# A graph layer with neighbour means, projections, ReLU residual and row normalisation

A Trainium2 kernel in raw Bass, and a series of changes to it. Each change is traced through the code, then its result is given.

The fast path makes two passes, each run by `run_steps` as a software pipeline in which every engine works on tiles at fixed offsets from step `s`. Pass B (`step_b`) takes groups of 256 nodes: SP loads `X`, DVE and ACT normalise it, PE transposes it and multiplies it in high and low parts, and SP stores `out` together with the sums and row statistics. Pass A (`step_a`) takes pairs of 128-row windows of the `dense` edge list: Pool gathers rows by the indices in `IDX`, DVE builds the same-destination matrix `SEL`, PE sums and counts with it, and Pool scatters the finished rows. Most SBUF buffers have two or six slots, and counting semaphores order every hand-over between engines and DMAs. A second path, `general`, is partly left out.

## The inputs

The reference program's inputs, by name, type and shape:

~~~text
x: float32 [50000, 512]
src: int32 [62500]
dst: int32 [62500]
L0_gnn_W_l: float32 [512, 512]
L0_gnn_b_l: float32 [512]
L0_gnn_W_r: float32 [512, 512]
L0_gnn_gamma: float32 [512]
L0_gnn_beta: float32 [512]
~~~

## The kernel

This version passes the check below. Parts that the changes do not touch are left out, as marked.

~~~python
import concourse.bass as bass
from concourse import mybir
from contextlib import ExitStack
LANES = 128
PAIR = 2
UNROLL = 6
WINDOW = 128
STRIDE = 120
RUN = WINDOW - STRIDE + 1
FAR = 1 << 20
class Step:
    def __init__(self, at, total, reg=None):
        self.at, self.total, self.reg = at, total, reg
    def plus(self, k):
        return Step(self.at + k, self.total, self.reg)
    def exists(self):
        return self.reg is not None or 0 <= self.at < self.total
    def times(self, m, k):
        if self.reg is None:
            return m * self.at + k
        return self.reg * (m * UNROLL) + (m * self.at + k)
    def slot(self, n):
        return self.at % n
    def turn(self, n, m=1, k=0):
        if self.reg is None:
            return m * (self.at // n) + k
        return self.reg * (m * (UNROLL // n)) + (m * (self.at // n) + k)
def run_steps(eng, total, ahead, behind, body):
    loops = max(total - 1 - ahead - UNROLL, 0) // UNROLL
    for at in range(-ahead, UNROLL):
        body(Step(at, total))
    if loops:
        with eng.Fori(0, loops) as reg:
            for u in range(UNROLL):
                body(Step(UNROLL + u, total, reg))
    for at in range(UNROLL + UNROLL * loops, total + behind):
        body(Step(at, total))
def gnn_kernel(nc, x, src, dst, w_l, b_l, w_r, gamma, beta, out):
    f32, f32r, i32 = mybir.dt.float32, mybir.dt.float32r, mybir.dt.int32
    ALU, ACT, AX = mybir.AluOpType, mybir.ActivationFunctionType, mybir.AxisListType
    N, D = x.shape
    E = src.shape[0]
    KC = D // LANES
    EPS = 1e-5
    GROUP = PAIR * LANES
    NG = -(-N // GROUP)
    P = max(p for p in range(1, LANES + 1) if E % p == 0)
    C = E // P
    MORE = max(E - N, 0)
    NA = max(-(-MORE // (PAIR * STRIDE)), 1)
    ROWS = NA * PAIR * STRIDE + WINDOW
    BODIES = NG // UNROLL
    PER_BODY = -(-C // BODIES)
    QUOTA = [PER_BODY * (u + 1) // UNROLL - PER_BODY * u // UNROLL for u in range(UNROLL)]
    CPAD = PER_BODY * -(-NG // UNROLL)
    SUMW = D + 4
    NT = -(-N // LANES)
    SROWS = LANES * -(-(N + LANES) // LANES)
    STATW = D + 2
    assert C <= D
    dense = nc.dram_tensor("dense_edges", (ROWS, 3), i32, kind="Internal").ap()
    sums = nc.dram_tensor("pass_b_sums", (N, STATW), f32, kind="Internal").ap()
    table = nc.dram_tensor("sum_table", (SROWS, SUMW), f32, kind="Internal").ap()
    ctx = ExitStack()
    with ctx:
        def sb(name, shape, dt=f32):
            return ctx.enter_context(nc.sbuf_tensor(name, shape, dt))
        def sem(name):
            return ctx.enter_context(nc.semaphore(name))
# ... lines 70 to 75 left out
        X = sb("x_rows", [LANES, UNROLL, PAIR, D])
        G = sb("src_rows", [LANES, 2, PAIR, D])
        ZX = sb("z_rows", [LANES, 2, PAIR, D])
        ZG = sb("z_src", [LANES, 2, PAIR, D])
        XT = sb("z_T", [LANES, 2, PAIR, D])
        T = sb("sums", [LANES, UNROLL, PAIR, STATW])
        XH, XL = sb("z_T_hi", [LANES, 2, PAIR, D], f32r), sb("z_T_lo", [LANES, 2, PAIR, D], f32r)
        SH, SL = sb("mean_T_hi", [LANES, D], f32r), sb("mean_T_lo", [LANES, D], f32r)
        Y = sb("y_rows", [LANES, 2, PAIR, D])
        O = sb("out_rows", [LANES, 2, PAIR, D])
        SEL = sb("same_dst", [LANES, 2, PAIR, LANES])
        DB = sb("dst_wide", [LANES, 2, PAIR, LANES])
        def stats(name, slots=2):
            both = sb(name + "_rs_nm", [LANES, slots, PAIR, 2])
            return (sb(name + "_bn", [LANES, 2, PAIR, 6]), sb(name + "_mv", [LANES, 2, PAIR, 2]),
                    sb(name + "_sd", [LANES, 2, PAIR]), both[:, :, :, 0], both[:, :, :, 1], both, slots)
        xs, gs, ys = stats("xst", UNROLL), stats("gst"), stats("yst")
        IDX = sb("edge_idx", [LANES, UNROLL, PAIR, 3], i32)
        NID = sb("node_idx", [LANES, UNROLL, PAIR], i32)
        DCF = sb("dst_f", [LANES, UNROLL, PAIR])
        CNT, RC = sb("count", [LANES, 2, PAIR]), sb("rcount", [LANES, 2, PAIR])
# ... lines 97 to 99 left out
        def copy_of_list(i):
            return T[0:P, 2 + i // PAIR, i % PAIR, 0:C]
# ... lines 102 to 106 left out
        REC = sb("records", [P, CPAD, 4], i32)
        STG = sb("rec_stage", [P, UNROLL, max(QUOTA), 4], i32)
# ... lines 109 to 113 left out
        PT = [ctx.enter_context(nc.psum_tensor(f"pT{t}", [LANES, D], f32)) for t in range(PAIR)]
        PS = [ctx.enter_context(nc.psum_tensor(f"pS{t}", [LANES, D], f32)) for t in range(PAIR)]
        PL = [ctx.enter_context(nc.psum_tensor(f"pL{t}", [LANES, D], f32)) for t in range(PAIR)]
        PR = [ctx.enter_context(nc.psum_tensor(f"pR{t}", [LANES, D], f32)) for t in range(PAIR)]
        PZ = [PL, PR]
# ... lines 119 to 121 left out
        s_chain, s_viol, s_flagp, s_flag = sem("dve_setup_chain"), sem("violations"), sem("flag_psum"), sem("flag_set")
        s_passed = sem("waits_passed")
        s_tail, s_pool0 = sem("tail_written"), sem("pool_setup_chain")
        b_ld = [sem(f"b_x_in{i}") for i in range(UNROLL)]
# ... lines 126 to 132 left out
        b_sc = [sem(f"b_scattered{i}") for i in range(UNROLL)]
        a_idx = [sem(f"a_idx_in{i}") for i in range(UNROLL)]
        a_gx = [sem(f"a_x_gathered{i}") for i in range(UNROLL)]
        a_gg = [sem(f"a_src_gathered{i}") for i in range(UNROLL)]
        a_gt = [sem(f"a_sums_gathered{i}") for i in range(UNROLL)]
        a_st = [sem(f"a_out_scattered{i}") for i in range(2)]
        b_stat = sem("b_x_stats_kept")
        a_bn, a_var, a_sd, a_rs, a_nm = (sem("a_in_" + n) for n in ("bn", "var", "sd", "rs", "nm"))
        a_prep, a_D, a_sel, a_cnt, a_cnt1, a_rc = (
            sem("a_" + n) for n in ("dst_ready", "dst_psum", "same_dst", "count_psum", "count", "rcount"))
        a_zx, a_zg, a_U, a_hi, a_lo, a_z = (
            sem("a_" + n) for n in ("z_rows", "z_src", "diff_sum_T", "hi", "lo", "product"))
        a_t1, a_y, a_ybn, a_yvar, a_ysd, a_yrs, a_ynm, a_out = (
# ... lines 146 to 149 left out
        block = ctx.enter_context(nc.Block())
        def wide(ap, n):
            return ap.to_broadcast([ap.shape[0], n])
        def node_rows(dram, s):
            if s.reg is None:
                base = min(s.at * GROUP, N - GROUP)
                rows = dram[base:base + GROUP, :]
            else:
                rows = dram[bass.ds(s.times(GROUP, 0), GROUP), :]
            return rows.rearrange("(p t) d -> p t d", t=PAIR)
        def windows(s):
            def one(t):
                if s.reg is None:
                    b = s.at * PAIR * STRIDE + t * STRIDE
                    return dense[b:b + WINDOW, :]
                return dense[bass.ds(s.times(PAIR * STRIDE, t * STRIDE), WINDOW), :]
            return [one(t) for t in range(PAIR)]
        def b_done(eng):
            for i in range(2):
                eng.wait_ge(b_st[i], 16 * len(range(i, NG, 2)))
                eng.wait_ge(b_ts[i], 16 * len(range(i, NG, 2)))
        def scatters(i):
            return PER_BODY * (i // UNROLL) + sum(QUOTA[:i % UNROLL]) < C
        def wait_alone(eng, semaphore, value):
            eng.wait_ge(semaphore, value)
            eng.sem_inc(s_passed, 1)
# ... lines 176 to 182 left out
        EDGE_DVE, EDGE_ACT, EDGE_PE = 17, 2, 2
        T_DVE, T_ACT, T_PE = 16, 5, 2
        def CHUNK_DVE(k, n):
            return k * EDGE_DVE + n
        def CHUNK_ACT(k, n):
            return k * EDGE_ACT + n
        def CHUNK_PE(k, n):
            return k * EDGE_PE + n
        def TILE_DVE(i, n):
            return i * T_DVE + (C * EDGE_DVE + n)
        def TILE_ACT(i, n):
            return i * T_ACT + (C * EDGE_ACT + n)
        def TILE_PE(i, n):
            return i * T_PE + (C * EDGE_PE + n)
        @block.sync
        def _(sp):
# ... lines 199 to 217 left out
            def b_load(s):
                if s.plus(-UNROLL).exists():
                    sp.wait_ge(b_y, s.plus(-UNROLL).times(PAIR, PAIR))
                sp.dma_start(X[:, s.slot(UNROLL), :, :], node_rows(x, s)).then_inc(b_ld[s.slot(UNROLL)], 16)
            def b_store_sums(s):
                sp.wait_ge(b_t, s.times(PAIR, PAIR))
                sp.wait_ge(b_stat, s.times(1, 1))
                if s.at == NG - 1:
                    sp.wait_ge(b_ts[s.plus(-1).slot(2)], s.plus(-1).turn(2, 16, 16))
                sp.dma_start(node_rows(sums, s), T[:, s.slot(2), :, :]).then_inc(b_ts[s.slot(2)], 16)
            def b_store(s):
                sp.wait_ge(b_out, s.times(PAIR, PAIR))
                if s.at == NG - 1:
                    sp.wait_ge(b_st[s.plus(-1).slot(2)], s.plus(-1).turn(2, 16, 16))
                sp.dma_start(node_rows(out, s), O[:, s.slot(2), :, :]).then_inc(b_st[s.slot(2)], 16)
            def a_load(n):
                old = n.plus(-UNROLL)
                if old.exists():
                    sp.wait_ge(a_prep, old.times(1, 1))
                    for done in (a_gx, a_gg, a_gt):
                        wait_alone(sp, done[n.slot(UNROLL)], n.turn(UNROLL, 16 * PAIR))
                for t, rows in enumerate(windows(n)):
                    sp.dma_start(IDX[:, n.slot(UNROLL), t, :], rows).then_inc(a_idx[n.slot(UNROLL)], 16)
            def step_b(s):
                if s.plus(5).exists():
                    b_load(s.plus(5))
                if s.plus(-2).exists():
                    b_store(s.plus(-2))
                if s.exists():
                    b_store_sums(s)
                if s.at == NG - 2 and s.reg is None:
                    sp.wait_ge(s_tail, 16)
                    for u in range(UNROLL):
                        sp.wait_ge(b_sc[u], 16 * QUOTA[u] * len([i for i in range(u, NG, UNROLL) if scatters(i)]))
                    for n in range(min(5, NA)):
                        a_load(Step(n, NA))
            def step_a(s):
                n = s.plus(5)
                if n.exists() and (s.reg is not None or s.at >= 0):
                    a_load(n)
            def fast():
                sp.wait_ge(s_pool0, 2)
                sp.dma_start(dense[MORE:ROWS, :].rearrange("(a r) c -> a (r c)", a=1),
                             tail_rec[0:1, :]).then_inc(s_tail, 16)
                run_steps(sp, NG, 5, 2, step_b)
                run_steps(sp, NA, 5, 2, step_a)
                for i in range(2):
                    sp.wait_ge(a_st[i], 16 * PAIR * len(range(i, NA, 2)))
            def general():
                sp.wait_ge(s_setup, 1)
                sp.wait_ge(s_pool0, 2)
                zero = S2[:, :]
                with sp.Fori(0, SROWS // LANES) as i:
# ... lines 271 to 278 left out
                def tile(i, base):
                    sp.dma_start(X[:, 0, 0, :], x[base, :]).then_inc(g_in, 16)
                    sp.dma_start(S2[:, :], table[base, :]).then_inc(g_in, 16)
                    sp.wait_ge(g_act, TILE_ACT(i, 5))
                    sp.dma_start(out[base, :], O[:, 0, 0, :]).then_inc(g_st, 16)
                    wait_alone(sp, g_st, i * 16 + 16)
# ... lines 285 to 289 left out
        def _(pool):
# ... lines 291 to 297 left out
                               base=0, pattern=[[-1, LANES]], channel_multiplier=1)
            pool.iota(e_no[:, :], pattern=[[1, C]], base=0, channel_multiplier=C)
            pool.iota(IDX[:, 0, 0, 0:1], pattern=[[0, 1]], base=0, channel_multiplier=1).then_inc(s_const, 1)
            pool.memset(tail_rec[:, :], FAR)
            pool.memset(STG[:, :, :, :], 0).then_inc(s_pool0, 1)
            pool.memset(S2[:, :], 0.0).then_inc(s_pool0, 1)
            pool.wait_ge(s_viol, 2)
            pool.memset(T[:, 2:, :, :], 0.0).then_inc(s_pool0, 1)
            def b_scatter(s):
                q, u = QUOTA[s.slot(UNROLL)], s.slot(UNROLL)
                if not q or s.reg is None and not scatters(s.at):
                    return
                col = s.turn(UNROLL, PER_BODY, sum(QUOTA[:u]))
                if s.plus(-UNROLL).exists():
                    pool.wait_ge(b_sc[u], s.turn(UNROLL, 16 * q))
                cols = slice(col, col + q) if s.reg is None else bass.ds(col, q)
                pool.tensor_copy(STG[:, u, 0:q, :], REC[:, cols, :]).then_inc(b_stage, 1)
                wait_alone(pool, b_stage, s.times(1, 1))
                for j in range(q):
                    pool.indirect_dma_start(
                        out=dense[:, :], out_offset=bass.IndirectOffsetOnAxis(ap=STG[:, u, j, 3:4], axis=0),
                        in_=STG[:, u, j, 0:3], in_offset=None,
                        bounds_check=ROWS - 1, oob_is_err=False).then_inc(b_sc[u], 16)
            def step_b(s):
                if s.exists():
                    b_scatter(s)
                n = s.plus(1)
                if n.exists():
                    for t in range(PAIR):
                        pool.wait_ge(b_hi, n.times(PAIR, t + 1))
                        if s.plus(-1).exists():
                            pool.wait_ge(b_z, s.plus(-1).times(PAIR, t + 1))
                        pool.tensor_tensor(XL[:, n.slot(2), t, :], XT[:, n.slot(2), t, :],
                                           XH[:, n.slot(2), t, :].bitcast(f32), ALU.subtract).then_inc(b_lo, 1)
            def gather(to, rows, idx, done):
                pool.indirect_dma_start(out=to, out_offset=None, in_=rows,
                                        in_offset=bass.IndirectOffsetOnAxis(ap=idx, axis=0),
                                        bounds_check=N - 1, oob_is_err=False).then_inc(done, 16)
            def gather_rows(n):
                q = n.slot(UNROLL)
                pool.wait_ge(a_idx[q], n.turn(UNROLL, 16 * PAIR, 16 * PAIR))
                if n.plus(-UNROLL).exists():
                    wait_alone(pool, a_y, n.plus(-UNROLL).times(PAIR, PAIR))
                for t in range(PAIR):
                    gather(X[:, q, t, :], x[:, :], IDX[:, q, t, 1:2], a_gx[q])
            def gather_sources(n):
                q = n.slot(UNROLL)
                if n.plus(-2).exists():
                    wait_alone(pool, a_zg, n.plus(-2).times(PAIR, PAIR))
                for t in range(PAIR):
                    gather(G[:, n.slot(2), t, :], x[:, :], IDX[:, q, t, 0:1], a_gg[q])
            def gather_sums(n):
                q = n.slot(UNROLL)
                if n.plus(-UNROLL).exists():
                    wait_alone(pool, a_t1, n.plus(-UNROLL).times(PAIR, PAIR))
                for t in range(PAIR):
                    gather(T[:, q, t, :], sums[:, :], IDX[:, q, t, 1:2], a_gt[q])
            EARLY = min(2, NA)
            def step_a(s):
                n, y = s.plus(4), s.plus(-2)
                if n.exists() and (s.reg is not None or n.at >= EARLY):
                    gather_rows(n)
                    gather_sums(n)
                if y.exists():
                    for t in range(PAIR):
                        wait_alone(pool, a_out, y.times(PAIR, t + 1))
                        pool.indirect_dma_start(
                            out=out[:, :], out_offset=bass.IndirectOffsetOnAxis(ap=NID[:, y.slot(UNROLL), t:t + 1], axis=0),
                            in_=O[:, y.slot(2), t, :], in_offset=None,
                            bounds_check=N - 1, oob_is_err=False).then_inc(a_st[y.slot(2)], 16)
                if n.exists() and (s.reg is not None or n.at >= EARLY):
                    gather_sources(n)
            def fast():
                pool.wait_ge(s_setup, 1)
                run_steps(pool, NG, 5, 2, step_b)
                for n in range(EARLY):
                    wait_alone(pool, a_idx[n], 16 * PAIR)
                    gather_sources(Step(n, NA))
                wait_alone(pool, b_y, NG * PAIR)
                for n in range(EARLY):
                    gather_rows(Step(n, NA))
                b_done(pool)
                for n in range(EARLY):
                    gather_sums(Step(n, NA))
                run_steps(pool, NA, 5, 2, step_a)
# ... lines 383 to 394 left out
        def _(dve):
            v = nc.vector
            links = [0]
            def link(ins):
                links[0] += 1
                ins.then_inc(s_chain, 1)
                dve.wait_ge(s_chain, links[0])
# ... lines 402 to 435 left out
            dve.wait_ge(s_flagp, 1)
            v.tensor_copy(flag[:, :], PT[0][0:1, 0:1]).then_inc(s_flag, 1)
            dve.wait_ge(s_small, 48)
            for k in range(KC):
# ... lines 440 to 443 left out
            for w in range(2):
                for k in range(KC):
# ... lines 446 to 448 left out
                    v.tensor_scalar(scaled[w][:, k // PAIR, k % PAIR, :], bank[:, :], gcol[:, k:k + 1], None,
                                    ALU.mult).then_inc(s_wdone, 1)
            def flat(b):
                return b[:, :, :, :].rearrange("p a b d -> p (a b) d")
# ... lines 453 to 462 left out
            link(v.memset(G[:, :, :, :], 0.0))
            v.tensor_tensor(bias_s[:, :], bias_l[:, :], bias_r[:, :], ALU.add).then_inc(s_setup, 1)
            def reciprocal(st, s, sd_ready, done):
                wait_alone(dve, sd_ready, s.times(1, 1))
                return v.reciprocal(st[3][:, s.slot(st[6]), :], st[2][:, s.slot(2), :]).then_inc(done, 1)
            def minus_mean(st, s, rs_done, done):
                dve.wait_ge(rs_done, s.times(1, 1))
                v.scalar_tensor_tensor(out=st[4][:, s.slot(st[6]), :], in0=st[1][:, s.slot(2), :, 0], scalar=-1.0,
                                       in1=st[3][:, s.slot(st[6]), :], op0=ALU.mult, op1=ALU.mult).then_inc(done, 1)
            def y_stats(s, t, y_done, bn_done):
                dve.wait_ge(y_done, s.times(PAIR, t + 1))
                v.bn_stats(ys[0][:, s.slot(2), t, :], Y[:, s.slot(2), t, :]).then_inc(bn_done, 1)
            def y_aggr(s, t, bn_done, var_done):
                wait_alone(dve, bn_done, s.times(PAIR, t + 1))
                v.bn_aggr(ys[1][:, s.slot(2), t, :], ys[0][:, s.slot(2), t, :]).then_inc(var_done, 1)
            def step_b(s):
                n, e = s.plus(3), s.plus(-1)
                slot = s.slot(2)
                def total(t):
                    dve.wait_ge(b_z, s.times(PAIR, t + 1))
                    if s.plus(-2).exists() and t == 0:
                        dve.wait_ge(b_ts[slot], s.turn(2, 16))
                    v.tensor_tensor(T[:, slot, t, 0:D], PZ[slot][t][:, :], bias_s[:, :], ALU.add).then_inc(b_t, 1)
                def rectified(t):
                    if s.plus(-2).exists():
                        dve.wait_ge(b_out, s.plus(-2).times(PAIR, t + 1))
                    dve.wait_ge(b_t, s.times(PAIR, t + 1))
                    v.scalar_tensor_tensor(out=Y[:, slot, t, :], in0=T[:, slot, t, 0:D], scalar=0.0,
                                           in1=X[:, s.slot(UNROLL), t, :], op0=ALU.max, op1=ALU.add).then_inc(b_y, 1)
                def x_stats(t):
                    if t == 0:
                        dve.wait_ge(b_ld[n.slot(UNROLL)], n.turn(UNROLL, 16, 16))
                        if s.plus(1).exists():
                            dve.wait_ge(b_zn, s.plus(1).times(PAIR, PAIR))
                    v.bn_stats(xs[0][:, n.slot(2), t, :], X[:, n.slot(UNROLL), t, :]).then_inc(b_bn, 1)
                if s.exists():
                    total(0)
                if e.exists():
                    reciprocal(ys, e, b_ysd, b_yrs)
                if s.exists():
                    v.tensor_scalar(T[:, slot, :, D:STATW], xs[5][:, s.slot(UNROLL), :, :], -1.0, None,
                                    ALU.mult).then_inc(b_stat, 1)
                    rectified(0)
                if e.exists():
                    minus_mean(ys, e, b_yrs, b_ynm)
                if s.exists():
                    total(1)
                if n.exists():
                    x_stats(0)
                if s.exists():
                    rectified(1)
                if n.exists():
                    x_stats(1)
                if s.exists():
                    y_stats(s, 0, b_y, b_ybn)
                if n.exists():
                    for t in range(PAIR):
                        wait_alone(dve, b_bn, n.times(PAIR, t + 1))
                        v.bn_aggr(xs[1][:, n.slot(2), t, :], xs[0][:, n.slot(2), t, :]).then_inc(b_var, 1)
                if s.exists():
                    y_stats(s, 1, b_y, b_ybn)
                if n.exists():
                    reciprocal(xs, n, b_sd, b_rs)
                if s.exists():
                    y_aggr(s, 0, b_ybn, b_yvar)
                if n.exists():
                    minus_mean(xs, n, b_rs, b_nm)
                if s.exists():
                    y_aggr(s, 1, b_ybn, b_yvar)
            def step_a(s):
                e, m, n, g = s.plus(-1), s.plus(1), s.plus(2), s.plus(3)
                slot, q = s.slot(2), s.slot(UNROLL)
                def total(t):
                    if t == 0:
                        dve.wait_ge(a_gt[q], s.turn(UNROLL, 16 * PAIR, 16 * PAIR))
                        dve.wait_ge(a_rc, s.times(1, 1))
                    dve.wait_ge(a_z, s.times(PAIR, t + 1))
                    if s.plus(-2).exists():
                        dve.wait_ge(a_out, s.plus(-2).times(PAIR, t + 1))
                    v.scalar_tensor_tensor(out=Y[:, slot, t, :], in0=PZ[slot][t][:, :], scalar=RC[:, slot, t:t + 1],
                                           in1=T[:, q, t, 0:D], op0=ALU.mult, op1=ALU.add).then_inc(a_t1, 1)
                def rectified(t):
                    dve.wait_ge(a_t1, s.times(PAIR, t + 1))
                    v.scalar_tensor_tensor(out=Y[:, slot, t, :], in0=Y[:, slot, t, :], scalar=0.0,
                                           in1=X[:, q, t, :], op0=ALU.max, op1=ALU.add).then_inc(a_y, 1)
                def same_dst(t):
                    if s.exists():
                        dve.wait_ge(a_U, s.times(PAIR, PAIR))
                    dve.wait_ge(a_D, n.times(PAIR, t + 1))
                    v.tensor_scalar(SEL[:, n.slot(2), t, :], PT[t][:, 0:LANES], DCF[:, n.slot(UNROLL), t:t + 1],
                                    None, ALU.is_equal).then_inc(a_sel, 1)
                def dst_wide(t):
                    r = g.slot(UNROLL)
                    if t == 0:
                        if m.exists():
                            dve.wait_ge(a_D, m.times(PAIR, PAIR))
                        dve.wait_ge(a_idx[r], g.turn(UNROLL, 16 * PAIR, 16 * PAIR))
                    v.tensor_copy(DB[:, g.slot(2), t, :], wide(IDX[:, r, t, 1:2], LANES))
                    if t == PAIR - 1:
                        old = g.plus(-UNROLL)
                        if old.exists():
                            dve.wait_ge(a_st[old.slot(2)], old.turn(2, 16 * PAIR, 16 * PAIR))
                        v.tensor_copy(DCF[:, r, :], IDX[:, r, :, 1])
                        v.tensor_tensor(NID[:, r, :], IDX[:, r, :, 2], slot_far[:, :], ALU.add).then_inc(a_prep, 1)
                def low_part(t):
                    dve.wait_ge(a_hi, m.times(PAIR, t + 1))
                    if e.exists():
                        dve.wait_ge(a_z, e.times(PAIR, t + 1))
                    v.tensor_tensor(XL[:, m.slot(2), t, :], PS[t][:, :], XH[:, m.slot(2), t, :].bitcast(f32),
                                    ALU.subtract).then_inc(a_lo, 1)
                def source_stats(t):
                    if t == 0:
                        dve.wait_ge(a_gg[g.slot(UNROLL)], g.turn(UNROLL, 16 * PAIR, 16 * PAIR))
                        if m.exists():
                            dve.wait_ge(a_zg, m.times(PAIR, PAIR))
                    v.bn_stats(gs[0][:, g.slot(2), t, :], G[:, g.slot(2), t, :]).then_inc(a_bn, 1)
                def source_aggr(t):
                    wait_alone(dve, a_bn, g.times(PAIR, t + 1))
                    v.bn_aggr(gs[1][:, g.slot(2), t, :], gs[0][:, g.slot(2), t, :]).then_inc(a_var, 1)
                if s.exists():
                    total(0)
                if e.exists():
                    reciprocal(ys, e, a_ysd, a_yrs)
                if n.exists():
                    reciprocal(gs, n, a_sd, a_rs)
                if s.exists():
                    rectified(0)
                if e.exists():
                    minus_mean(ys, e, a_yrs, a_ynm)
                if n.exists():
                    minus_mean(gs, n, a_rs, a_nm)
                if g.exists():
                    dst_wide(0)
                if n.exists():
                    same_dst(0)
                if m.exists():
                    low_part(0)
                if s.exists():
                    total(1)
                if g.exists():
                    dst_wide(1)
                if n.exists():
                    same_dst(1)
                if m.exists():
                    low_part(1)
                if s.exists():
                    rectified(1)
                if m.exists():
                    dve.wait_ge(a_cnt, m.times(1, 1))
                    for t in range(PAIR):
                        count = v.tensor_scalar(CNT[:, m.slot(2), t:t + 1], PT[t][:, LANES:LANES + 1], 1.0, None,
                                                ALU.add)
                    count.then_inc(a_cnt1, 1)
                if g.exists():
                    source_stats(0)
                if m.exists():
                    dve.wait_ge(a_cnt1, m.times(1, 1))
                    v.reciprocal(RC[:, m.slot(2), :], CNT[:, m.slot(2), :]).then_inc(a_rc, 1)
                if s.exists():
                    y_stats(s, 0, a_y, a_ybn)
                if g.exists():
                    source_stats(1)
                    source_aggr(0)
                if s.exists():
                    y_stats(s, 1, a_y, a_ybn)
                if g.exists():
                    source_aggr(1)
                if s.exists():
                    y_aggr(s, 0, a_ybn, a_yvar)
                if s.exists():
                    y_aggr(s, 1, a_ybn, a_yvar)
            def fast():
                run_steps(dve, NG, 5, 2, step_b)
                dve.wait_ge(b_out, NG * PAIR)
                run_steps(dve, NA, 5, 2, step_a)
            def general():
                def count(at):
                    seen = [0]
                    def then(ins):
                        seen[0] += 1
                        ins.then_inc(g_dve, 1)
                        wait_alone(dve, g_dve, at(seen[0]))
# ... lines 645 to 707 left out
        def _(act):
            a = nc.scalar
            def sqrt(sd, mv, slot, eps, ready, value, done):
                act.wait_ge(ready, value)
                a.activation(sd[:, slot, :], mv[:, slot, :, 1], ACT.Sqrt, bias=eps[:, 0:1]).then_inc(done, 1)
            def normalized(to, rows, st, slot, t):
                return a.activation(to, rows, ACT.Identity, bias=st[4][:, slot, t:t + 1],
                                    scale=st[3][:, slot, t:t + 1])
            def step_b(s):
                m = s.plus(1)
                if m.exists():
                    for t in range(PAIR):
                        act.wait_ge(b_T, m.times(PAIR, t + 1))
                        if s.plus(-1).exists():
                            act.wait_ge(b_z, s.plus(-1).times(PAIR, t + 1))
                        a.activation(XT[:, m.slot(2), t, :], PT[t][:, :], ACT.Identity).then_inc(b_xt, 1)
                        a.activation(XH[:, m.slot(2), t, :], PT[t][:, :], ACT.Identity).then_inc(b_hi, 1)
                n, e, y = s.plus(2), s.plus(-1), s.plus(-2)
                if n.exists():
                    sqrt(xs[2], xs[1], n.slot(2), eps1, b_var, n.times(PAIR, PAIR), b_sd)
                if y.exists():
                    act.wait_ge(b_ynm, y.times(1, 1))
                    if y.plus(-2).exists():
                        act.wait_ge(b_st[y.slot(2)], y.turn(2, 16))
                    for t in range(PAIR):
                        normalized(O[:, y.slot(2), t, :], Y[:, y.slot(2), t, :], ys, y.slot(2), t).then_inc(b_out, 1)
                if e.exists():
                    sqrt(ys[2], ys[1], e.slot(2), eps4, b_yvar, e.times(PAIR, PAIR), b_ysd)
                if n.exists():
                    act.wait_ge(b_nm, n.times(1, 1))
                    if s.exists():
                        act.wait_ge(b_T, s.times(PAIR, PAIR))
                    for t in range(PAIR):
                        normalized(ZX[:, n.slot(2), t, :], X[:, n.slot(UNROLL), t, :], xs, n.slot(UNROLL),
                                   t).then_inc(b_zn, 1)
            def step_a(s):
                y, e, m, n = s.plus(-2), s.plus(-1), s.plus(1), s.plus(2)
                if e.exists():
                    sqrt(ys[2], ys[1], e.slot(2), eps4, a_yvar, e.times(PAIR, PAIR), a_ysd)
                if n.exists():
                    sqrt(gs[2], gs[1], n.slot(2), eps1, a_var, n.times(PAIR, PAIR), a_sd)
                if m.exists():
                    for t in range(PAIR):
                        act.wait_ge(a_U, m.times(PAIR, t + 1))
                        if e.exists():
                            act.wait_ge(a_z, e.times(PAIR, t + 1))
                        a.activation(XH[:, m.slot(2), t, :], PS[t][:, :], ACT.Identity).then_inc(a_hi, 1)
                if y.exists():
                    act.wait_ge(a_ynm, y.times(1, 1))
                    if y.plus(-2).exists():
                        act.wait_ge(a_st[y.slot(2)], y.turn(2, 16 * PAIR))
                    elif y.at == 0:
                        b_done(act)
                    for t in range(PAIR):
                        normalized(O[:, y.slot(2), t, :], Y[:, y.slot(2), t, :], ys, y.slot(2), t).then_inc(a_out, 1)
                if n.exists():
                    q = n.slot(UNROLL)
                    if s.exists():
                        act.wait_ge(a_U, s.times(PAIR, PAIR))
                    act.wait_ge(a_nm, n.times(1, 1))
                    for t in range(PAIR):
                        normalized(ZG[:, n.slot(2), t, :], G[:, n.slot(2), t, :], gs, n.slot(2), t).then_inc(a_zg, 1)
                    act.wait_ge(a_gx[q], n.turn(UNROLL, 16 * PAIR, 16 * PAIR))
                    act.wait_ge(a_gt[q], n.turn(UNROLL, 16 * PAIR, 16 * PAIR))
                    for t in range(PAIR):
                        a.activation(ZX[:, n.slot(2), t, :], X[:, q, t, :], ACT.Identity, bias=T[:, q, t, D + 1:D + 2],
                                     scale=T[:, q, t, D:D + 1]).then_inc(a_zx, 1)
            def fast():
                run_steps(act, NG, 5, 2, step_b)
                act.wait_ge(b_z, NG * PAIR)
                run_steps(act, NA, 5, 2, step_a)
            def general():
                with act.Fori(0, C) as k:
                    act.wait_ge(g_dve, CHUNK_DVE(k, 4))
                    a.activation(gs[2][0:P, 0, 0:1], gs[1][0:P, 0, 0, 1:2], ACT.Sqrt,
                                 bias=eps1[0:P, 0:1]).then_inc(g_act, 1)
                    act.wait_ge(g_dve, CHUNK_DVE(k, 6))
                    a.activation(ZG[0:P, 0, 0, :], G[0:P, 0, 0, :], ACT.Identity, bias=gs[4][0:P, 0, 0:1],
                                 scale=gs[3][0:P, 0, 0:1]).then_inc(g_act, 1)
                def tile(i):
                    act.wait_ge(g_dve, TILE_DVE(i, 2))
                    a.activation(xs[2][:, 0, 0:1], xs[1][:, 0, 0, 1:2], ACT.Sqrt, bias=eps1[:, 0:1]).then_inc(g_act, 1)
                    act.wait_ge(g_dve, TILE_DVE(i, 8))
                    normalized(ZX[:, 0, 0, :], X[:, 0, 0, :], xs, 0, 0).then_inc(g_act, 1)
                    act.wait_ge(g_pe, TILE_PE(i, 1))
                    a.activation(XH[:, 0, 0, :], PT[0][:, :], ACT.Identity)
                    a.activation(SH[:, :], PS[0][:, :], ACT.Identity).then_inc(g_act, 1)
                    act.wait_ge(g_dve, TILE_DVE(i, 14))
                    a.activation(ys[2][:, 0, 0:1], ys[1][:, 0, 0, 1:2], ACT.Sqrt, bias=eps4[:, 0:1]).then_inc(g_act, 1)
                    act.wait_ge(g_dve, TILE_DVE(i, 16))
                    normalized(O[:, 0, 0, :], Y[:, 0, 0, :], ys, 0, 0).then_inc(g_act, 1)
                with act.Fori(0, NT - 1) as i:
# ... lines 800 to 803 left out
        def _(pe):
            m_ = nc.tensor
            def chunk(b, k):
                return b[:, k * LANES:(k + 1) * LANES]
# ... lines 808 to 816 left out
            pe.wait_ge(s_const, 1)
            pe.wait_ge(s_viol, 1)
            m_.matmul(PT[0][0:1, 0:1], v_sum[:, :], ones[0:P, 0:1], start=True, stop=True).then_inc(s_flagp, 1)
            pe.wait_ge(s_w, 32)
            for w, full in enumerate((G, ZG)):
                for k in range(KC):
# ... lines 823 to 825 left out
                    for o in range(KC):
                        last = m_.transpose(chunk(bank, o), chunk(full[:, o // PAIR, o % PAIR, :], k), ident[:, :])
                    last.then_inc(s_wT, 1)
            pe.wait_ge(s_wdone, 2 * KC)
            for k in range(KC):
                m_.matmul(PS[0][:, :], bwide[:, k, :], Y[:, k // PAIR, k % PAIR, :], start=k == 0, stop=k == KC - 1)
            for k in range(KC):
                m_.matmul(PL[0][:, :], bwide[:, k, :], O[:, k // PAIR, k % PAIR, :], start=k == 0, stop=False)
            m_.matmul(PL[0][:, :], ones[0:1, :], blrow[0:1, :], start=False, stop=True).then_inc(s_bias, 1)
            def transposed(bank, rows):
                for k in range(KC):
                    last = m_.transpose(chunk(bank, k), chunk(rows, k), ident[:, :])
                return last
            def step_b(s):
                n = s.plus(1)
                if n.exists():
                    for t in range(PAIR):
                        pe.wait_ge(b_zn, n.times(PAIR, t + 1))
                        if s.exists():
                            pe.wait_ge(b_hi, s.times(PAIR, t + 1))
                        transposed(PT[t], ZX[:, n.slot(2), t, :]).then_inc(b_T, 1)
                if s.exists():
                    for t in range(PAIR):
                        if s.plus(-2).exists():
                            pe.wait_ge(b_t, s.plus(-2).times(PAIR, t + 1))
                        product(PZ[s.slot(2)][t][:, :], XH[:, s.slot(2), t, :], XL[:, s.slot(2), t, :], ws_hi, ws_lo,
                                lambda: pe.wait_ge(b_hi, s.times(PAIR, t + 1)),
                                lambda: pe.wait_ge(b_lo, s.times(PAIR, t + 1))).then_inc(b_z, 1)
            def step_a(s):
                m, n, g = s.plus(1), s.plus(2), s.plus(3)
                for t in range(PAIR):
                    if m.exists():
                        pe.wait_ge(a_sel, m.times(PAIR, t + 1))
                        pe.wait_ge(a_zg, m.times(PAIR, t + 1))
                        pe.wait_ge(a_zx, m.times(PAIR, t + 1))
                        if s.exists():
                            pe.wait_ge(a_lo, s.times(PAIR, t + 1))
                        for k in range(KC):
                            m_.matmul(chunk(PS[t], k), chunk(ZG[:, m.slot(2), t, :], k),
                                      SEL[:, m.slot(2), t, :], start=True, stop=False)
                            last = m_.matmul(chunk(PS[t], k), chunk(ZX[:, m.slot(2), t, :], k),
                                             SEL[:, m.slot(2), t, :], start=False, stop=True)
                        last.then_inc(a_U, 1)
                    if s.exists():
                        if s.plus(-2).exists():
                            pe.wait_ge(a_t1, s.plus(-2).times(PAIR, t + 1))
                        product(PZ[s.slot(2)][t][:, :], XH[:, s.slot(2), t, :], XL[:, s.slot(2), t, :], wl_hi, wl_lo,
                                lambda: pe.wait_ge(a_hi, s.times(PAIR, t + 1)),
                                lambda: pe.wait_ge(a_lo, s.times(PAIR, t + 1))).then_inc(a_z, 1)
                if m.exists():
                    pe.wait_ge(a_cnt1, m.times(1, 1))
                if n.exists():
                    pe.wait_ge(a_sel, n.times(PAIR, PAIR))
                    for t in range(PAIR):
                        last = m_.matmul(PT[t][:, LANES:LANES + 1], SEL[:, n.slot(2), t, :], ones[:, 0:1],
                                         start=True, stop=True)
                    last.then_inc(a_cnt, 1)
                if g.exists():
                    pe.wait_ge(a_prep, g.times(1, 1))
                    for t in range(PAIR):
                        m_.matmul(PT[t][:, 0:LANES], DB[:, g.slot(2), t, :], ident[:, :],
                                  start=True, stop=True).then_inc(a_D, 1)
            def fast():
                pe.wait_ge(s_setup, 1)
                run_steps(pe, NG, 5, 2, step_b)
                pe.wait_ge(b_hi, NG * PAIR)
                pe.wait_ge(b_t, NG * PAIR)
                run_steps(pe, NA, 5, 2, step_a)
            def general():
# ... lines 895 to 903 left out
                def tile(i):
                    pe.wait_ge(g_dve, TILE_DVE(i, 8))
                    pe.wait_ge(g_act, TILE_ACT(i, 2))
                    transposed(PT[0], ZX[:, 0, 0, :])
                    transposed(PS[0], ZG[:, 0, 0, :]).then_inc(g_pe, 1)
                    pe.wait_ge(g_dve, TILE_DVE(i, 9))
                    ready = lambda: None
# ... lines 911 to 917 left out
_INS = ["x", "src", "dst", "L0_gnn_W_l", "L0_gnn_b_l", "L0_gnn_W_r", "L0_gnn_gamma", "L0_gnn_beta"]
def kernel(**inputs):
# ... lines 920 to 925 left out
    for name in _INS:
        a = _np.ascontiguousarray(inputs[name])
        arrays[f"in_{name}"] = a
        args.append(nc.dram_tensor(f"in_{name}", a.shape, _mybir.dt.from_np(a.dtype), kind="ExternalInput").ap())
    shape = arrays["in_x"].shape
    result = nc.dram_tensor("result", shape, _mybir.dt.float32, kind="ExternalOutput").ap()
# ... lines 932 to 935 left out
~~~

## The check

Each version is built for the chip and then run in the instruction-level simulator with its race detector on. The run must end, and the outputs must be finite and agree with the reference within bounds. A version can fail by a data race (a PSUM bank conflict among them), a semaphore race, a deadlock, NaN or inf, wrong values, a read of memory that it has not written, or a refusal by the build. The simulator fills memory that was never written with NaN and refuses most reads of bytes that still belong to an earlier tile.

## Change 1, to the kernel above

This one passes the check and is taken as given; some later changes start from it.

~~~diff
--- before.py
+++ after.py
@@ -301,8 +301,6 @@
             pool.memset(tail_rec[:, :], FAR)
             pool.memset(STG[:, :, :, :], 0).then_inc(s_pool0, 1)
             pool.memset(S2[:, :], 0.0).then_inc(s_pool0, 1)
-            pool.wait_ge(s_viol, 2)
-            pool.memset(T[:, 2:, :, :], 0.0).then_inc(s_pool0, 1)
             def b_scatter(s):
                 q, u = QUOTA[s.slot(UNROLL)], s.slot(UNROLL)
                 if not q or s.reg is None and not scatters(s.at):
@@ -547,7 +545,7 @@
                                            in1=X[:, q, t, :], op0=ALU.max, op1=ALU.add).then_inc(a_y, 1)
                 def same_dst(t):
                     if s.exists():
-                        dve.wait_ge(a_U, s.times(PAIR, PAIR))
+                        dve.wait_ge(a_cnt, s.times(1, 1))
                     dve.wait_ge(a_D, n.times(PAIR, t + 1))
                     v.tensor_scalar(SEL[:, n.slot(2), t, :], PT[t][:, 0:LANES], DCF[:, n.slot(UNROLL), t:t + 1],
                                     None, ALU.is_equal).then_inc(a_sel, 1)
~~~

## Change 2, to the kernel above

~~~diff
--- before.py
+++ after.py
@@ -221,7 +221,6 @@
                 sp.dma_start(X[:, s.slot(UNROLL), :, :], node_rows(x, s)).then_inc(b_ld[s.slot(UNROLL)], 16)
             def b_store_sums(s):
                 sp.wait_ge(b_t, s.times(PAIR, PAIR))
-                sp.wait_ge(b_stat, s.times(1, 1))
                 if s.at == NG - 1:
                     sp.wait_ge(b_ts[s.plus(-1).slot(2)], s.plus(-1).turn(2, 16, 16))
                 sp.dma_start(node_rows(sums, s), T[:, s.slot(2), :, :]).then_inc(b_ts[s.slot(2)], 16)
@@ -233,9 +232,9 @@
             def a_load(n):
                 old = n.plus(-UNROLL)
                 if old.exists():
-                    sp.wait_ge(a_prep, old.times(1, 1))
                     for done in (a_gx, a_gg, a_gt):
                         wait_alone(sp, done[n.slot(UNROLL)], n.turn(UNROLL, 16 * PAIR))
+                    wait_alone(sp, a_prep, old.times(1, 1))
                 for t, rows in enumerate(windows(n)):
                     sp.dma_start(IDX[:, n.slot(UNROLL), t, :], rows).then_inc(a_idx[n.slot(UNROLL)], 16)
             def step_b(s):
~~~

The change drops the `b_stat` wait from `b_store_sums` and, in `a_load`, moves the `a_prep` wait after the three gather waits and issues it through `wait_alone`. Two things are to be checked: whether the `b_t` wait alone orders the write of columns `D:STATW` of `T` before the store reads them, and whether every reader of an `IDX` slot has finished before `a_load` refills it.

In DVE's `step_b`, `total(0)` posts `b_t`, then the line `v.tensor_scalar(T[:, slot, :, D:STATW], ...)` writes the statistics columns, then `rectified(0)` runs, and only afterwards does `total(1)` raise `b_t` to 2s + 2. `total(1)` is a later DVE instruction than that write, and the store starts only once `total(1)` has completed, so `sp.wait_ge(b_t, s.times(PAIR, PAIR))` covers columns `D:STATW`.

On DVE an `IDX` slot is read by the `DB` copies, the `DCF` copy and the `NID` op; the last of these posts `a_prep`. On Pool it supplies the offsets of three kinds of gather, each posting 2 × 16 = 32 per tile on that slot's own semaphore. For tiles 6 to 11, `n.turn(UNROLL, 16 * PAIR)` is 32, the full count of tile n − 6. Tile n's gathers cannot add to it, since Pool waits on `a_idx` first.

All four waits still precede the `IDX` load. SP issues only `s_passed` increments between them, so their order decides nothing.

Verdict: it passes the check.

Result: the version passed the check.

## Change 3, on top of change 1

~~~diff
--- before.py
+++ after.py
@@ -545,7 +545,7 @@
                                            in1=X[:, q, t, :], op0=ALU.max, op1=ALU.add).then_inc(a_y, 1)
                 def same_dst(t):
                     if s.exists():
-                        dve.wait_ge(a_cnt, s.times(1, 1))
+                        dve.wait_ge(a_U, s.times(PAIR, PAIR))
                     dve.wait_ge(a_D, n.times(PAIR, t + 1))
                     v.tensor_scalar(SEL[:, n.slot(2), t, :], PT[t][:, 0:LANES], DCF[:, n.slot(UNROLL), t:t + 1],
                                     None, ALU.is_equal).then_inc(a_sel, 1)
@@ -627,8 +627,21 @@
                     source_aggr(1)
                 if s.exists():
                     y_aggr(s, 0, a_ybn, a_yvar)
+                if g.exists():
+                    if m.exists():
+                        dve.wait_ge(a_D, m.times(PAIR, PAIR))
+                    old = g.plus(-UNROLL)
+                    if old.exists():
+                        dve.wait_ge(a_st[old.slot(2)], old.turn(2, 16 * PAIR, 16 * PAIR))
+                    r = g.slot(UNROLL)
+                    dve.wait_ge(a_idx[r], g.turn(UNROLL, 16 * PAIR, 16 * PAIR))
+                    v.tensor_copy(DB[:, g.slot(2), 0, :], wide(IDX[:, r, 0, 1:2], LANES))
                 if s.exists():
                     y_aggr(s, 1, a_ybn, a_yvar)
+                if g.exists():
+                    v.tensor_copy(DB[:, g.slot(2), 1, :], wide(IDX[:, r, 1, 1:2], LANES))
+                    v.tensor_copy(DCF[:, r, :], IDX[:, r, :, 1])
+                    v.tensor_tensor(NID[:, r, :], IDX[:, r, :, 2], slot_far[:, :], ALU.add).then_inc(a_prep, 1)
             def fast():
                 run_steps(dve, NG, 5, 2, step_b)
                 dve.wait_ge(b_out, NG * PAIR)
~~~

The change returns the `same_dst` wait to `a_U` and adds, late in DVE's `step_a`, writes of `DB`, `DCF` and `NID` with an `a_prep` increment, keeping the `dst_wide` calls. Two things are to be checked: whether the `a_prep` count still tells PE and `a_load` which step is prepared, and whether each `DB` write is ordered against the PE matmul that reads that slot.

`dst_wide(1)` ends by posting `a_prep`, and the added block posts it again, so each DVE step that has a `g` adds two. PE still waits for `g.times(1, 1)`, which is g + 1, and `a_load` for old + 1. After tile 0 alone the count is 2, enough to pass PE's wait for tile 1 before `DB` slot 1 is written. That is one fault, but it needs the second increment.

Step −3 has g = 0, while m = −2 does not exist. `dst_wide` writes both halves of `DB[:, 0, :, :]` and raises `a_prep` to 1, and PE may start its matmul on `DB[:, 0, 0, :]`.

DVE goes on through `source_stats` and `source_aggr`, which wait on `a_gg` and `a_bn`, neither posted by PE. The added block then skips the `a_D` wait because m is absent, skips `a_st` because `old` is absent, and finds `a_idx[0]` already at 32. It rewrites `DB[:, 0, 0, :]` with nothing ordering it after PE's read. This rewrite precedes the second `a_prep`, so the data race on `DB` is met first.

Verdict: it fails with a data race.

Result: the version failed with a data race.

~~~text
RaceCondition: Single-core race (core 0)
WRITE(dst_wide) without proper synchronization with prior op READ(dst_wide) which is PE instruction #6315, but this WRITE is only synchronized with PE instructions through #6314.
Prior Instruction I-7345 :  PE Matmult wait:S[a_dst_ready]>=1 out=[dt.float32@pT0_set:[[512, 128], [1, 128]]] in=[dt.float32@ident_set:[[128, 128], [1, 128]], dt.float32@dst_wide_set:[[512, 128], [1, 128]]] start_tensor_calc=True stop_tensor_calc=True tile_size=(128, 128) tile_position=(0, 0)  update:S[a_dst_psum]++1
Current Instruction I-3151 : DVE TensorCopy wait:S[a_idx_in0]>=32 out=[dt.float32@dst_wide_set:[[512, 128], [1, 128]]] in=[dt.int32@edge_idx_set+1:[[36, 128], [0, 128]]] 
~~~

## Change 4, to the kernel above

~~~diff
--- before.py
+++ after.py
@@ -585,8 +585,9 @@
                     reciprocal(ys, e, a_ysd, a_yrs)
                 if n.exists():
                     reciprocal(gs, n, a_sd, a_rs)
-                if s.exists():
-                    rectified(0)
+                if m.exists():
+                    dve.wait_ge(a_cnt, m.times(1, 1))
+                    v.tensor_scalar(CNT[:, m.slot(2), :], CNT[:, m.slot(2), :], 1.0, None, ALU.add).then_inc(a_cnt1, 1)
                 if e.exists():
                     minus_mean(ys, e, a_yrs, a_ynm)
                 if n.exists():
~~~

The change replaces the `rectified(0)` call in DVE's `step_a` with a wait on `a_cnt` and an in-place add of one to `CNT` that increments `a_cnt1`. Two things are to be checked: whether `a_y` still reaches the counts that `y_stats` and `gather_rows` wait for, and whether `CNT` is written before it is read and `a_cnt1` advances once per step.

`rectified(0)` posted one of the two `a_y` increments per step; `rectified(1)` posts the other. With the call gone, step 0 raises `a_y` to 1. `y_stats(s, 1, a_y, a_ybn)` waits for 2, and the only poster left is DVE itself, later in its own queue, so DVE would park there. Pool's `gather_rows` would also lack its count. This fault belongs to step 0.

Step −1 comes earlier and has m = 0. PE's step −2 has formed tile 0's count and posted `a_cnt` to 1, so the new wait passes. The new line then reads `CNT[:, 0, :]` as the input of its add. The line that fills this slot, `count = v.tensor_scalar(CNT[:, m.slot(2), t:t + 1], PT[t][:, LANES:LANES + 1], ...)`, stands further down the same step, after `rectified(1)`.

So at m = 0 the add reads `CNT` before its write, and this read of unwritten memory is met before step 0. The fill line still posts `a_cnt1` too, so that count advances twice per step, and its first increment no longer tells PE that `PT` has been read.

Verdict: it reads memory that it has not written, or goes out of bounds.

Result: the version read memory that it had not written, or went out of bounds.

~~~text
RuntimeError: Attempt to read data for sbuf tensor count (id: 48) accessed memory that's uninitialized
~~~

## Change 5, on top of change 1

~~~diff
--- before.py
+++ after.py
@@ -549,19 +549,6 @@
                     dve.wait_ge(a_D, n.times(PAIR, t + 1))
                     v.tensor_scalar(SEL[:, n.slot(2), t, :], PT[t][:, 0:LANES], DCF[:, n.slot(UNROLL), t:t + 1],
                                     None, ALU.is_equal).then_inc(a_sel, 1)
-                def dst_wide(t):
-                    r = g.slot(UNROLL)
-                    if t == 0:
-                        if m.exists():
-                            dve.wait_ge(a_D, m.times(PAIR, PAIR))
-                        dve.wait_ge(a_idx[r], g.turn(UNROLL, 16 * PAIR, 16 * PAIR))
-                    v.tensor_copy(DB[:, g.slot(2), t, :], wide(IDX[:, r, t, 1:2], LANES))
-                    if t == PAIR - 1:
-                        old = g.plus(-UNROLL)
-                        if old.exists():
-                            dve.wait_ge(a_st[old.slot(2)], old.turn(2, 16 * PAIR, 16 * PAIR))
-                        v.tensor_copy(DCF[:, r, :], IDX[:, r, :, 1])
-                        v.tensor_tensor(NID[:, r, :], IDX[:, r, :, 2], slot_far[:, :], ALU.add).then_inc(a_prep, 1)
                 def low_part(t):
                     dve.wait_ge(a_hi, m.times(PAIR, t + 1))
                     if e.exists():
@@ -589,16 +576,11 @@
                     minus_mean(ys, e, a_yrs, a_ynm)
                 if n.exists():
                     minus_mean(gs, n, a_rs, a_nm)
-                if g.exists():
-                    dst_wide(0)
-                if n.exists():
                     same_dst(0)
                 if m.exists():
                     low_part(0)
                 if s.exists():
                     total(1)
-                if g.exists():
-                    dst_wide(1)
                 if n.exists():
                     same_dst(1)
                 if m.exists():
@@ -627,8 +609,21 @@
                     source_aggr(1)
                 if s.exists():
                     y_aggr(s, 0, a_ybn, a_yvar)
+                if g.exists():
+                    if m.exists():
+                        dve.wait_ge(a_D, m.times(PAIR, PAIR))
+                    old = g.plus(-UNROLL)
+                    if old.exists():
+                        dve.wait_ge(a_st[old.slot(2)], old.turn(2, 16 * PAIR, 16 * PAIR))
+                    r = g.slot(UNROLL)
+                    dve.wait_ge(a_idx[r], g.turn(UNROLL, 16 * PAIR, 16 * PAIR))
+                    v.tensor_copy(DB[:, g.slot(2), 0, :], wide(IDX[:, r, 0, 1:2], LANES))
                 if s.exists():
                     y_aggr(s, 1, a_ybn, a_yvar)
+                if g.exists():
+                    v.tensor_copy(DB[:, g.slot(2), 1, :], wide(IDX[:, r, 1, 1:2], LANES))
+                    v.tensor_copy(DCF[:, r, :], IDX[:, r, :, 1])
+                    v.tensor_tensor(NID[:, r, :], IDX[:, r, :, 2], slot_far[:, :], ALU.add).then_inc(a_prep, 1)
             def fast():
                 run_steps(dve, NG, 5, 2, step_b)
                 dve.wait_ge(b_out, NG * PAIR)
@@ -850,7 +845,7 @@
                                 lambda: pe.wait_ge(b_hi, s.times(PAIR, t + 1)),
                                 lambda: pe.wait_ge(b_lo, s.times(PAIR, t + 1))).then_inc(b_z, 1)
             def step_a(s):
-                m, n, g = s.plus(1), s.plus(2), s.plus(3)
+                m, g = s.plus(1), s.plus(3)
                 for t in range(PAIR):
                     if m.exists():
                         pe.wait_ge(a_sel, m.times(PAIR, t + 1))
@@ -871,16 +866,17 @@
                                 lambda: pe.wait_ge(a_hi, s.times(PAIR, t + 1)),
                                 lambda: pe.wait_ge(a_lo, s.times(PAIR, t + 1))).then_inc(a_z, 1)
                 if m.exists():
-                    pe.wait_ge(a_cnt1, m.times(1, 1))
-                if n.exists():
-                    pe.wait_ge(a_sel, n.times(PAIR, PAIR))
-                    for t in range(PAIR):
-                        last = m_.matmul(PT[t][:, LANES:LANES + 1], SEL[:, n.slot(2), t, :], ones[:, 0:1],
+                    if s.exists():
+                        pe.wait_ge(a_cnt1, s.times(1, 1))
+                    for t in range(PAIR):
+                        last = m_.matmul(PT[t][:, LANES:LANES + 1], SEL[:, m.slot(2), t, :], ones[:, 0:1],
                                          start=True, stop=True)
                     last.then_inc(a_cnt, 1)
                 if g.exists():
                     pe.wait_ge(a_prep, g.times(1, 1))
                     for t in range(PAIR):
+                        if s.plus(2).exists():
+                            pe.wait_ge(a_sel, s.plus(2).times(PAIR, t + 1))
                         m_.matmul(PT[t][:, 0:LANES], DB[:, g.slot(2), t, :], ident[:, :],
                                   start=True, stop=True).then_inc(a_D, 1)
             def fast():
~~~

The change moves the `dst_wide` work to the end of DVE's `step_a`, issues the count matmul one step later, and has PE wait on `a_sel` before each `a_D` matmul. Two things are to be checked: whether the reordered waits on `a_prep`, `a_sel`, `a_cnt` and `a_cnt1` form no cycle, and whether every `PT` and `SEL` read finishes before those bytes are overwritten.

DVE's step s ends by posting `a_prep` for tile s + 3, and PE's step s forms that tile's `a_D`. PE's new `a_sel` wait names tile s + 2, whose `same_dst` stands earlier in DVE's step s. The count for tile s + 1 needs `a_cnt1` from DVE's step s − 1 and feeds DVE's step s before its `a_prep`. Each wait points to an earlier step or an earlier line, so these waits close no circle.

At s = −1, PE has m = 0. It waits for `a_sel` 1 and 2, forms `PS`, and skips the `a_cnt1` wait because s does not exist. The count matmul then writes `PT[0][:, LANES:LANES + 1]`. PE's step −2 already posted `a_D` 3 for tile 1, so DVE's `same_dst(0)` can be reading `PT[0][:, 0:LANES]`. That read posts `a_sel` 3, which PE awaits only later, before the `a_D` matmul of tile 2.

The Trainium skill ("PSUM — Partial Sum Buffer") says two engines collide on one bank and quadrant, reads included, even at disjoint columns. PE's write and DVE's read of `PT[0]` are unordered, a race that harms a chip too.

Verdict: it fails with a data race.

Result: the version failed with a data race.

~~~text
PsumBankConflict: PSUM bank conflict (core 0): PE WRITE(pT0) and the earlier DVE READ(pT0) both use PSUM bank 0, partitions 0-31, and nothing orders them: the earlier instruction is DVE instruction #3419 and engine PE is only synchronized with DVE instructions through #3416. Two engines may not access one 2048-byte PSUM bank within the same 32-partition quadrant at the same time, reads included and whether or not their bytes overlap (here partitions 0-127 on DVE and 0-127 on PE): the bank is one single-ported RAM per partition and the hardware does not arbitrate. On trn2 the NEFF runs to completion and NRT reports TRAINIUM_NC_ERROR_TYPE_PSUM_COLLISION (NRT_EXEC_COMPLETED_WITH_ERR, code 1004), a colliding read can return corrupted data and a colliding Activation or DVE write is mostly dropped; measured for every pairing of a PE write, an Activation read or write and a DVE read or write in one block, clean across quadrants and across banks. Order the two with a semaphore wait, or put them on different banks. (neuron-cc's scheduler fences such pairs, in a pass concourse does not run; Tile serializes the accesses to each PSUM bank.)
[cut]
~~~

## Change 6, to the kernel above

~~~diff
--- before.py
+++ after.py
@@ -764,12 +764,11 @@
                     q = n.slot(UNROLL)
                     if s.exists():
                         act.wait_ge(a_U, s.times(PAIR, PAIR))
-                    act.wait_ge(a_nm, n.times(1, 1))
-                    for t in range(PAIR):
-                        normalized(ZG[:, n.slot(2), t, :], G[:, n.slot(2), t, :], gs, n.slot(2), t).then_inc(a_zg, 1)
                     act.wait_ge(a_gx[q], n.turn(UNROLL, 16 * PAIR, 16 * PAIR))
                     act.wait_ge(a_gt[q], n.turn(UNROLL, 16 * PAIR, 16 * PAIR))
-                    for t in range(PAIR):
+                    act.wait_ge(a_nm, n.times(1, 1))
+                    for t in range(PAIR):
+                        normalized(ZG[:, n.slot(2), t, :], G[:, n.slot(2), t, :], gs, n.slot(2), t).then_inc(a_zg, 1)
                         a.activation(ZX[:, n.slot(2), t, :], X[:, q, t, :], ACT.Identity, bias=T[:, q, t, D + 1:D + 2],
                                      scale=T[:, q, t, D:D + 1]).then_inc(a_zx, 1)
             def fast():
~~~

The change moves ACT's `a_gx` and `a_gt` waits ahead of the `a_nm` wait and merges the two loops, so that `ZG` and `ZX` are written alternately for each `t`. Two things are to be checked: whether no gather that ACT now awaits before writing `ZG` itself depends on that step's `a_zg`, and whether each `a_zg` and `a_zx` count still covers the data its waiters use.

Pool's `step_a` issues `gather_rows(n)` and `gather_sums(n)` before `gather_sources(n)`, the call that waits on `a_zg`, and that wait names tile n − 2. Ahead of tile n's row gather, Pool's queue holds `gather_sources` of tile n − 1, which needs `a_zg` of tile n − 3. The two gathers themselves need `a_idx`, and `a_y` and `a_t1` of tile n − 6. Tiles 0 and 1 are gathered in Pool's `fast` before `run_steps(pool, NA, 5, 2, step_a)`. ACT posts `a_zg` for tile n − 3 three steps before it writes tile n, so no awaited gather depends on tile n's own `a_zg`.

ACT's order becomes `ZG` t = 0, `ZX` t = 0, `ZG` t = 1, `ZX` t = 1. The Trainium skill ("TensorE: Matmul & The Clock Gate") makes ACT a strict FIFO, so each semaphore on its own still counts t = 0 and then t = 1, two per tile. PE waits for 2m + t + 1 on both, and Pool and DVE wait for both `ZG` halves. The `a_U` wait still stands before all four writes, protecting the slots PE read for tile n − 2.

Verdict: it passes the check.

Result: the version passed the check.
